# A change to a kernel

A Trainium2 kernel in raw Bass. Each change is traced through the code before it is run; then its result is given, and at the end why.

## The kernel

This version passes the check below. Parts that the changes do not touch are left out, as marked.

~~~python
from contextlib import ExitStack
import concourse.bass as bass
from concourse import mybir
F32 = mybir.dt.float32
BF16 = mybir.dt.bfloat16
I32 = mybir.dt.int32
U32 = mybir.dt.uint32
ALU = mybir.AluOpType
ACT = mybir.ActivationFunctionType
AX = mybir.AxisListType
P = 128
NEG = -1.0e30
MAGIC = 12582912.0
LN_EPS = 1e-5
def decoder_layer(nc, x, ctx_in, w_qkv, w_out, wq, bq, wk, bk, wv, bv, expert_sel, keys, values, out, rows_dram, parts_dram):
    B, S, D = x.shape
    LK, TXT = ctx_in.shape[1:]
    NE, _, ES = keys.shape
    TOPK, HEADS, DH, WIN = 4, 16, 16, 64
    DC = D // P
    TB = S // P
    NT = B * TB
    PAIRS = HEADS // 2
    HC = HEADS // DC
    GP = PAIRS // DC
    NQ = S // WIN
    NG = NQ * DC
    SG = 3
    VC = 2 * DH + 1
    TXT2 = TXT - P
    ROW = D + 2
    SEG = P + B * S
    NTILES = B * S * TOPK // P + NE
    NP2 = NTILES // 2
    RING = 4
    TABLE_STEPS = 14
    PAD_ID = 1 << 20
    with ExitStack() as stack:
        def sb(name, shape, dt=F32):
            return stack.enter_context(nc.sbuf_tensor(name, shape, dt))
        def ps(name):
            return stack.enter_context(nc.psum_tensor(name, [P, 512], F32))
        def sem(name):
            return stack.enter_context(nc.semaphore(name))
        ident = sb("ident", [P, P])
        ident_bf = sb("ident_bf", [P, P], BF16)
        mask = sb("mask", [P, GP, P], BF16)
        mask0 = sb("mask0", [P, GP, WIN], BF16)
        earlier = sb("earlier", [P, P], BF16)
        ones_bf = sb("ones_bf", [P, P], BF16)
        zeros = sb("zeros", [P, NE])
        e_index = sb("e_index", [P, TB * TOPK, NE])
        e_start = sb("e_start", [P, TB, NE])
        row_id = sb("row_id", [P, TB, TOPK], I32)
        eps_col = sb("eps_col", [P, 1])
        pad_rows = sb("pad_rows", [P, ROW])
        wqkv_sb = sb("wqkv_sb", [P, DC, 3 * D])
        wo_sb = sb("wo_sb", [P, 2, D])
        wq_sb = sb("wq_sb", [P, DC, D])
        wk_sb = sb("wk_sb", [P, D])
        wk2_sb = sb("wk2_sb", [TXT2, D])
        wv_sb = sb("wv_sb", [P, D])
        wv2_sb = sb("wv2_sb", [TXT2, D])
        bq_sb = sb("bq_sb", [P, DC])
        bk_sb = sb("bk_sb", [P, DC])
        bv_sb = sb("bv_sb", [LK, D])
        sel_rows = sb("sel_rows", [NE, D])
        sel_t = sb("sel_t", [P, DC, NE])
        keys_sb = sb("keys_sb", [P, NE, DC, ES])
        values_sb = sb("values_sb", [P, NE, D])
        ctx_sb = sb("ctx_sb", [LK, B, TXT])
        ctx_t = sb("ctx_t", [P, B * LK])
# ... lines 73 to 113 left out
        onehot = sb("onehot", [P, TB * TOPK, NE])
        picked = sb("picked", [P, TB, NE], BF16)
        so_far = sb("so_far", [P, NE], BF16)
        place = sb("place", [P, TB, NE])
        prod = sb("prod", [P, TB * TOPK, NE])
# ... lines 119 to 126 left out
        JOBS = ["xt", "q", "k", "v", "at", "op", "x2t", "x1t", "lg", "cq", "rk", "cs", "p2t", "co"]
        LATE = {**{j: 0 for j in ("xt", "q", "k", "v")},
# ... lines 129 to 140 left out
        chain_p = sem("chain_p")
        ln1_step = sem("ln1_step")
        ln2_step = sem("ln2_step")
        topk_step = sem("topk_step")
        slot_step = sem("slot_step")
        ln3_step = sem("ln3_step")
        stats_done = sem("stats_done")
        row_id_done = sem("row_id_done")
# ... lines 149 to 174 left out
        picked_done = sem("picked_done")
        slots_done = sem("slots_done")
        scattered = sem("scattered")
        pads_in = sem("pads_in")
        out_in = sem("out_in")
        def room(t, at, shape):
            flat = t[:].rearrange("p a b -> p (a b)")[:, at:at + shape[0] * shape[1]]
            return flat.rearrange("p (a b) -> p a b", a=shape[0])
        spare = qx[:].rearrange("p n h q -> p (n h q)")
        xs_last = spare[:, 0:TB * TOPK * ROW].rearrange("p (t k r) -> p t k r", t=TB, k=TOPK)
        def xs_of(b):
            return xs_last if isinstance(b, int) and b == B - 1 else xs[:]
        def slot_of(b):
            return slot_last if isinstance(b, int) and b == B - 1 else slot
# ... lines 189 to 206 left out
        counted = sem("counted")
# ... lines 208 to 220 left out
        PR = 4
        QT = 4
# ... lines 223 to 226 left out
        st3 = sb("st3", [P, NT, 6])
        mv3 = sb("mv3", [P, NT, 2])
        ln3 = sb("ln3", [P, 7, NT])
        parts_in = [sem(f"parts_in{i}") for i in range(PR)]
        half_done = sem("half_done")
# ... lines 232 to 238 left out
        def w(eng, s, n):
            if not isinstance(n, int) or n > 0:
                eng.wait_ge(s, n)
            if not isinstance(n, int):
                eng.sem_inc(passed[eng_name(eng)], 1)
        def eng_name(eng):
            return str(eng.engine)
        def bank_free(eng, job, b):
            n = JOBS.index(job)
            last = JOBS[n - 3] if n >= 3 else JOBS[{0: 12, 1: 13, 2: 11}[n]]
            count = b - LATE[last] + (1 if n >= 3 else 0)
            w(eng, freed[last], min(count, B) if isinstance(b, int) else count)
        class Steps:
            def __init__(self, eng, s, per):
                self.eng, self.sem, self.per = eng, s, per
            def begin(self, b):
                self.base, self.n = b * self.per, 0
            def link(self, ins):
                self.n += 1
                ins.then_inc(self.sem, 1)
                self.eng.wait_ge(self.sem, self.base + self.n)
            def end(self):
                assert self.n == self.per, (self.n, self.per)
        def before(g):
            return {0: 2, 1: 2, 2: 5}.get(g, SG)
        def ctx_piece(i):
            return bank_m[(i + 1) % 3]
        def keys_of(qb):
            return (0, WIN) if qb == 0 else (WIN * (qb - 1), P)
# ... lines 268 to 271 left out
        def _(sp):
            def x_of(b):
                return x[bass.ds(b, 1)].rearrange("a (t p) d -> p (a t) d", p=P)
# ... lines 275 to 286 left out
            def load_weights():
                w_heads = w_out.rearrange("(a r d) n -> a d r n", r=2, d=DH)
                for a in range(PAIRS):
                    sp.dma_start(wo_sb[DH * a:DH * a + DH], w_heads[a]).then_inc(weights_in, 16)
                sp.dma_start(xr[:], x_of(0)).then_inc(xr_in, 16)
                sp.dma_start(wq_sb[:], wq.rearrange("(c p) n -> p c n", p=P)).then_inc(weights_in, 16)
                sp.dma_start(bq_sb[:], bq.rearrange("(c p) -> p c", p=P), allow_slow_non_contiguous=True).then_inc(weights_in, 16)
            def spread(b):
                w(sp, freed["q"], b + 1)
                w(sp, s_ready, NG * b)
                for j in range(HC):
                    sp.dma_start(qx[DH * j:DH * j + DH, :, j, :],
                                 qt[DH * j:DH * j + DH, :, :].rearrange("p c (n q) -> p (c n) q", q=WIN)).then_inc(qx_in[j // 2], 16)
                w(sp, freed["v"], b + 1)
                sp.dma_start(vw[0:WIN, 2], vw[WIN:P, 0]).then_inc(vw_in, 16)
                sp.dma_start(vw[WIN:P, 2], vw[0:WIN, 1]).then_inc(vw_in, 16)
            def next_x(b):
                w(sp, done["xt"], b)
                sp.dma_start(xf[:], x_of(b)).then_inc(xf_in, 16)
            def next_residual(b):
                w(sp, freed["op"], b)
                sp.dma_start(xr[:], x_of(b)).then_inc(xr_in, 16)
            def keep_x2(b):
                w(sp, x2_done, TB * (b + 1))
                sp.dma_start(x2_all[:, bass.ds(b * TB, TB), :], xs_of(b)[:, :, 0, 0:D]).then_inc(x2_kept, 16)
            EB = NE // B
            def experts_of(b):
                e = bass.ds(b * EB, EB)
                for c in range(DC):
                    sp.dma_start(keys_sb[:, e, c, :], keys[e, c * P:c * P + P, :].rearrange("e p f -> p e f"))\
                        .then_inc(experts_in, 16)
                sp.dma_start(values_sb[:, e, :], values[e].rearrange("e f v -> f e v")).then_inc(experts_in, 16)
                sp.dma_start(rows_dram.rearrange("(e r) d -> r e d", e=NE)[0:P, e],
                             pad_rows[:].unsqueeze(1).broadcast_to([P, EB, ROW])).then_inc(pads_in, 16)
# ... lines 321 to 329 left out
            experts_of(1)
            with sp.Fori(2, B - 1) as b:
                next_x(b + 1)
                spread(b)
# ... lines 334 to 345 left out
            def rows_of(i, k):
                w(sp, gx_done, i - RING + 1)
                w(sp, ids_kept, i - RING + 1)
                for j in range(2):
                    r = sp.value_load(row_tab[0:1, bass.ds(i * 2 + j, 1)], min_val=0, max_val=(NE - 1) * SEG + SEG - P)
                    sp.dma_start(xg[k][:, j, :], rows_dram[bass.ds(r, P), :]).then_inc(xg_in[k], 16)
            for k in range(RING):
                rows_of(k, k)
            with sp.Fori(1, NP2 // RING) as m:
                for k in range(RING):
                    rows_of(m * RING + k, k)
            for k in range(RING):
                w(sp, y_sent[k], 32 * (NP2 // RING))
            parts = parts_dram.rearrange("(t p k) d -> t p k d", p=P, k=TOPK)
            def parts_of(t, k):
                w(sp, half_done, t - PR + 1)
                sp.dma_start(parts_sb[k], parts[bass.ds(t, 1)].rearrange("a p k d -> (a p) k d")).then_inc(parts_in[k], 16)
            for k in range(PR):
                parts_of(k, k)
            with sp.Fori(1, NT // PR) as m:
                for k in range(PR):
                    parts_of(m * PR + k, k)
# ... lines 368 to 376 left out
        def _(pool):
            count = [0]
            def link(ins):
                count[0] += 1
                ins.then_inc(chain_p, 1)
                w(pool, chain_p, count[0])
# ... lines 383 to 403 left out
            link(pool.memset(zeros[:], 0.0))
            link(pool.memset(so_far[:], 0.0))
            link(pool.memset(eps_col[:], LN_EPS))
            link(pool.iota(e_index[:], pattern=[[0, TB * TOPK], [1, NE]], base=0, channel_multiplier=0,
                           allow_small_or_imprecise_dtypes=True))
# ... lines 409 to 418 left out
            def scatter(b):
                w(pool, slots_done, b + 1)
                for t in range(TB):
                    for k in range(TOPK):
                        n = t * TOPK + k
                        pool.indirect_dma_start(rows_dram, bass.IndirectOffsetOnAxis(ap=slot_of(b)[:, n:n + 1], axis=0),
                                                xs_of(b)[:, t, k, :], None).then_inc(scattered, 16)
            with pool.Fori(0, B - 1) as b:
                scatter(b)
            scatter(B - 1)
            def send(i, k):
                w(pool, y_copied, i + 1)
                for j in range(2):
                    pool.indirect_dma_start(parts_dram, bass.IndirectOffsetOnAxis(ap=id_gate[k][:, j, 0:1].bitcast(U32), axis=0),
                                            yb[k][:, j, :], None, bounds_check=B * S * TOPK - 1,
                                            oob_is_err=False).then_inc(y_sent[k], 16)
            with pool.Fori(0, NP2 // RING) as m:
                for k in range(RING):
                    send(m * RING + k, k)
            def halves(t, k, m):
                w(pool, parts_in[k], m * 16 + 16)
                w(pool, sum_step, t - k % 2 - 2)
                pool.tensor_tensor(out=half[k // 2][:, k % 2, :, :], in0=parts_sb[k][:, 0:2, :], in1=parts_sb[k][:, 2:4, :],
                                   op=ALU.add).then_inc(half_done, 1)
            for k in range(PR):
                halves(k, k, 0)
            with pool.Fori(1, NT // PR) as m:
                for k in range(PR):
                    halves(m * PR + k, k, m)
        @block.tensor
        def _(pe):
            HB = B // 2
# ... lines 451 to 478 left out
            def turn(job, b, src):
                bank_free(pe, job, b)
                for c in range(DC):
                    for t in range(TB):
                        o = job_bank[job][:, c * S + t * P:c * S + t * P + P]
                        last = pe.transpose(o, src(t, c), ident[:])
                last.then_inc(done[job], 1)
            def project(job, b, weights, src):
                bank_free(pe, job, b)
                for c in range(DC):
                    for k in range(DC):
                        last = pe.matmul(job_bank[job][:, c * S:c * S + S], weights(k, c), src[:, k, :],
                                         start=(k == 0), stop=(k == DC - 1))
                last.then_inc(done[job], 1)
            def project_rows(job, b, src, weights):
                bank_free(pe, job, b)
                for t in range(TB):
                    for k in range(DC):
                        last = pe.matmul(job_bank[job][:, t * D:t * D + D], src[:, k, t * P:t * P + P], weights(k),
                                         start=(k == 0), stop=(k == DC - 1))
                last.then_inc(done[job], 1)
# ... lines 500 to 513 left out
            def turn_probs(b, g):
                kw = keys_of(g // DC)[1]
                n = b * NG + g
                pe.wait_ge(exp_done, n + 1)
                w(pe, pt_done, n)
                for a in range(GP):
                    last = pe.transpose(bank_t[0:kw, a * P:a * P + P], pb[g % SG][:, a * kw:a * kw + kw], ident[:])
                last.then_inc(t_done, 1)
# ... lines 522 to 536 left out
            def round_(b, front, tail, late):
# ... lines 538 to 593 left out
                for g in range(3, NG):
# ... lines 595 to 608 left out
                    if late and g == 5:
                        bank_free(pe, "rk", b)
                        pe.wait_ge(picked_done, t2 + 1)
                        o = job_bank["rk"]
                        pe.matmul(o[:, 0:NE], earlier[:], picked[:, 0, :], start=True, stop=False)
                        pe.matmul(o[:, 0:NE], ones_bf[:], so_far[:], start=False, stop=True)
                        pe.matmul(o[:, NE:2 * NE], earlier[:], picked[:, 1, :], start=True, stop=False)
                        pe.matmul(o[:, NE:2 * NE], ones_bf[:], picked[:, 0, :], start=False, stop=False)
                        pe.matmul(o[:, NE:2 * NE], ones_bf[:], so_far[:], start=False, stop=True).then_inc(done["rk"], 1)
                    if not tail:
                        continue
                    if g == 3:
                        pe.wait_ge(x1_done, t1 * TB + TB)
                        turn("x1t", b, lambda t, c: x1[:, t, c * P:c * P + P])
                    if g == 4:
                        pe.wait_ge(freed["x1t"], t1 + 1)
                        project("cq", b, lambda k, c: wq_sb[:, k, c * P:c * P + P], x1t)
                    if g == 5:
                        bank_free(pe, "cs", b)
                        pe.wait_ge(freed["cq"], t1 + 1)
                        for t in range(TB):
                            for k in range(DC):
                                last = pe.matmul(job_bank["cs"][:, t * LK:t * LK + LK], q2t[:, k, t * P:t * P + P],
                                                 k2t[:, k, bass.ds(t1 * LK, LK)], start=(k == 0), stop=(k == DC - 1))
                        last.then_inc(done["cs"], 1)
                    if g == 6:
                        bank_free(pe, "p2t", b)
                        w(pe, freed["cs"], t1 + 1)
                        for t in range(TB):
                            last = pe.transpose(job_bank["p2t"][0:LK, t * P:t * P + P], p2[:, t, :], ident[:])
                        last.then_inc(done["p2t"], 1)
                    if g == 7:
                        bank_free(pe, "co", b)
                        pe.wait_ge(freed["p2t"], t1 + 1)
                        for t in range(TB):
                            last = pe.matmul(job_bank["co"][:, t * D:t * D + D], p2t[:, t, :],
                                             v2[:, bass.ds(t1, 1), :].rearrange("k a d -> k (a d)"), start=True, stop=True)
                        last.then_inc(done["co"], 1)
            pe.wait_ge(ident_ready, 1)
            round_(0, True, False, False)
            pe.wait_ge(ctx_added, B)
            pe.wait_ge(weights_in, 16 * (2 + PAIRS))
            round_(1, True, True, False)
            round_(2, True, True, True)
            with pe.Fori(3, B) as b:
                round_(b, True, True, True)
            round_(B, False, True, True)
            round_(B + 1, False, False, True)
            pe.wait_ge(freed["rk"], B)
            pe.wait_ge(slots_done, B)
            pe.matmul(bank_o[:, 0:NE], ones_bf[:], so_far[:], start=True, stop=True).then_inc(counted, 1)
            pe.wait_ge(table_step, TABLE_STEPS)
            pe.transpose(bank_s[0][0:1, 0:NTILES], tile_col[0:NTILES, 0:1], ident[0:NTILES, 0:NTILES])
            pe.transpose(bank_s[1][0:1, 0:NTILES], tile_col[0:NTILES, 1:2], ident[0:NTILES, 0:NTILES]).then_inc(turned, 1)
            pe.wait_ge(tables, 2)
            pe.wait_ge(experts_in, 16 * 12)
            bank_x, bank_h, bank_y = bank_s, [bank_t, bank_m[0]], bank_m[1:]
            def tiles(s, k):
                if not isinstance(s, int) or s < NP2:
                    i, u = s, k % 2
                    pe.wait_ge(xg_in[k], (s - k) * 8 + 32)
                    w(pe, gx_copied, i - 1)
                    for j in range(2):
                        for c in range(DC):
                            last = pe.transpose(bank_x[u][:, (j * DC + c) * P:(j * DC + c) * P + P],
                                                xg[k][:, j, c * P:c * P + P], ident[:])
                    last.then_inc(gx_done, 1)
                if not isinstance(s, int) or 1 <= s <= NP2:
                    i, u = s - 1, (k + 1) % 2
                    pe.wait_ge(gx_copied, i + 1)
                    pe.wait_ge(weights_ready, i + 1)
                    w(pe, h_ready, i - 1)
                    for j in range(2):
                        for c in range(DC):
                            last = pe.matmul(bank_h[u][:, j * P:j * P + P],
                                             expert_keys[u][:].rearrange("p j (c f) -> p j c f", c=DC)[:, j, c, :],
                                             xgt[u][:, j, c, :], start=(c == 0), stop=(c == DC - 1))
                    last.then_inc(h_done, 1)
                if not isinstance(s, int) or 2 <= s <= NP2 + 1:
                    i, u = s - 2, k % 2
                    pe.wait_ge(h_ready, i + 1)
                    w(pe, y_copied, i - 1)
                    for j in range(2):
                        last = pe.matmul(bank_y[u][:, j * D:j * D + D], ht[u][:, j, :],
                                         expert_values[(k - 2) % RING][:, j, :], start=True, stop=True)
                    last.then_inc(y_done, 1)
            for s in range(RING):
                tiles(s, s)
            with pe.Fori(1, NP2 // RING) as m:
                for k in range(RING):
                    tiles(m * RING + k, k)
            for s in range(NP2, NP2 + 2):
                tiles(s, s % RING)
        @block.scalar
        def _(act):
            def exps(b, g):
                kw = keys_of(g // DC)[1]
                n = b * NG + g
                act.wait_ge(sub_done, n + 1)
                act.activation(pb[g % SG][:, 0:GP * kw], pb[g % SG][:, 0:GP * kw], ACT.Exp, scale=DH ** -0.5)\
                    .then_inc(exp_done, 1)
            def probs_copy(b, g):
                kw = keys_of(g // DC)[1]
                n = b * NG + g
                act.wait_ge(t_done, n + 1)
                w(act, pv_done, n - 1)
                act.activation(pt[g % 2][0:kw, :], bank_t[0:kw, :], ACT.Copy).then_inc(pt_done, 1)
            def evict(job, t, dst, src=None):
                act.wait_ge(done[job], t + 1)
                act.activation(dst, job_bank[job][:, 0:DC * S] if src is None else src, ACT.Copy).then_inc(freed[job], 1)
            def rstd(which, t, mv, buf):
                act.wait_ge(var_done[which], t * TB + TB)
                act.activation(buf[:, 1, :], mv[:, :, 1], ACT.Ln, bias=eps_col[:]).then_inc(ln_done[which], 1)
                act.wait_ge(ln_done[which], t + 1)
                act.activation(buf[:, 2, :], buf[:, 1, :], ACT.Exp, scale=-0.5).then_inc(rstd_done[which], 1)
            def round_(b, front, tail, late):
                t1, t2 = b - 1, b - 2
                if front:
                    w(act, done["v"], b)
                    evict("xt", b, xt[:].rearrange("p c s -> p (c s)"))
                if tail:
                    probs_copy(t1, NG - 2)
                if front:
                    w(act, s_ready, b * NG)
                    evict("q", b, qt[:].rearrange("p c s -> p (c s)"))
                if late:
                    rstd(1, t2, mv2, lnv2)
                if tail:
                    probs_copy(t1, NG - 1)
                    evict("at", t1, att_t[:].rearrange("p r (n i) -> p n r i", n=NQ),
                          job_bank["at"][:].rearrange("p (n r i) -> p n r i", n=NQ, r=2))
                if front:
                    exps(b, 0)
                if tail:
                    rstd(0, t1, mv1, lnv)
                if front:
                    exps(b, 1)
                if late:
                    evict("x2t", t2, x2t[:].rearrange("p c s -> p (c s)"))
                if front:
                    probs_copy(b, 0)
                    exps(b, 2)
                for g in range(3, NG):
                    if front:
                        probs_copy(b, g - 2)
                        exps(b, g)
                    if late and g == 4:
                        act.wait_ge(done["lg"], t2 + 1)
                        act.activation(ex[:].rearrange("p t e -> p (t e)"), job_bank["lg"][:, 0:TB * NE], ACT.Exp, scale=-1.0)\
                            .then_inc(freed["lg"], 1)
                    if not tail:
                        continue
                    if g == 3:
                        evict("x1t", t1, x1t[:].rearrange("p c s -> p (c s)"))
                    if g == 4:
                        act.wait_ge(done["cq"], t1 + 1)
                        for c in range(DC):
                            ins = act.activation(q2t[:, c, :], job_bank["cq"][:, c * S:c * S + S], ACT.Identity,
                                                 bias=bq_sb[:, c:c + 1])
                        ins.then_inc(freed["cq"], 1)
                    if g == 5:
                        act.wait_ge(cneg_done, t1 + 1)
                        for t in range(TB):
                            ins = act.activation(p2[:, t, :], job_bank["cs"][:, t * LK:t * LK + LK], ACT.Exp,
                                                 bias=cneg[:, t:t + 1], scale=D ** -0.5, accum_out=csum[:, t:t + 1])
                        ins.then_inc(freed["cs"], 1)
                    if g == 6:
                        evict("p2t", t1, p2t[:].rearrange("k t p -> k (t p)"), job_bank["p2t"][0:LK, 0:TB * P])
# ... lines 777 to 780 left out
            round_(2, True, True, True)
            with act.Fori(3, B) as b:
                round_(b, True, True, True)
            round_(B, False, True, True)
            round_(B + 1, False, False, True)
            w(act, tables, 2)
            def weights_of(i, k):
                w(act, h_done, i - 1)
                w(act, y_done, i - RING + 1)
                for j in range(2):
                    e = act.value_load(exp_tab[0:1, bass.ds(i * 2 + j, 1)], min_val=0, max_val=NE - 1)
                    act.activation(expert_keys[k % 2][:, j, :],
                                   keys_sb[:, bass.ds(e, 1), :, :].rearrange("p a c f -> p (a c f)"), ACT.Copy)
                    ins = act.activation(expert_values[k][:, j, :],
                                         values_sb[:, bass.ds(e, 1), :].rearrange("p a v -> p (a v)"), ACT.Copy)
                ins.then_inc(weights_ready, 1)
            for k in range(RING):
                weights_of(k, k)
            with act.Fori(1, NP2 // RING) as m:
                for k in range(RING):
                    weights_of(m * RING + k, k)
            def last_rstd(q):
                f = slice(QT * q, QT * q + QT)
                act.wait_ge(var3_done, QT * q + QT)
                act.activation(ln3[:, 0, f], mv3[:, f, 1], ACT.Ln, bias=eps_col[:]).then_inc(rstd3_done, 1)
                act.wait_ge(rstd3_done, 2 * q + 1)
                act.activation(ln3[:, 1, f], ln3[:, 0, f], ACT.Exp, scale=-0.5).then_inc(rstd3_done, 1)
            def last_rows(q):
                act.wait_ge(shift_done, q + 1)
                for t in range(QT * q, QT * q + QT):
                    act.activation(x2_all[:, t, :], x2_all[:, t, :], ACT.Identity, scale=ln3[:, 5, t:t + 1],
                                   bias=ln3[:, 6, t:t + 1]).then_inc(out_ready, 1)
            for q in range(NT // QT):
                last_rstd(q)
# ... lines 815 to 817 left out
        def _(dve):
            HB = B // 2
            dve.memset(qx[:], 0.0).then_inc(qx_cleared, 1)
            def keep_context():
                dve.wait_ge(ctx_turned, 1)
                for h in range(2):
                    f = slice(h * HB * LK, (h + 1) * HB * LK)
                    dve.tensor_copy(ctx_t[:, f], bank_s[1 + h][:, 0:HB * LK]).then_inc(ctx_kept, 1)
                    dve.tensor_copy(ctx2_t[:, f], [bank_t, bank_o][h][0:TXT2, 0:HB * LK]).then_inc(ctx_kept, 1)
                dve.tensor_copy(sel_t[:].rearrange("p c e -> p (c e)"), bank_s[1][:, HB * LK:HB * LK + DC * NE]).then_inc(ctx_kept, 1)
                dve.wait_ge(ctx_loaded, 16 * 8)
            def add_bias(i):
                dve.wait_ge(ctx_made, i + 1)
                bank = ctx_piece(i)
                if i < B // 2:
                    dve.tensor_tensor(out=v2[:, 2 * i:2 * i + 2, :], in0=bank[0:LK, :].rearrange("k (n d) -> k n d", n=2),
                                      in1=bv_sb[:].unsqueeze(1).broadcast_to([LK, 2, D]), op=ALU.add).then_inc(ctx_added, 1)
                else:
                    c, h = (i - B // 2) // 2, i % 2
                    dve.tensor_scalar(k2t[:, c, h * HB * LK:(h + 1) * HB * LK], bank[:, 0:HB * LK],
                                      bk_sb[:, c:c + 1], None, ALU.add).then_inc(ctx_added, 1)
            def soft_max(b, g):
                kw = keys_of(g // DC)[1]
                n = b * NG + g
                s3 = bank_s[g % SG][:, 0:GP * kw].rearrange("p (a j) -> p a j", a=GP)
                dve.wait_ge(s_ready, n + 1)
                dve.tensor_reduce(mx[g % SG][:], s3, AX.X, ALU.max).then_inc(mx_done, 1)
                w(dve, t_done, n - before(g) + 1)
                dve.wait_ge(mx_done, n + 1)
                dve.tensor_tensor(out=pb[g % SG][:, 0:GP * kw].rearrange("p (a j) -> p a j", a=GP), in0=s3,
                                  in1=mx[g % SG][:].unsqueeze(2).broadcast_to([P, GP, kw]), op=ALU.subtract)\
                    .then_inc(sub_done, 1)
            def normalise(b, g):
                qb, c = g // DC, g % DC
                n = b * NG + g
                o3 = bank_o[:, 0:GP * VC].rearrange("p (a v) -> p a v", a=GP)
                dve.wait_ge(pv_done, n + 1)
                dve.reciprocal(rs[g % 2][:], o3[:, :, 2 * DH]).then_inc(rs_done, 1)
                if g == 0:
                    w(dve, done["at"], b)
                dve.wait_ge(rs_done, n + 1)
                a3 = att[:, qb, c * GP * DH:(c + 1) * GP * DH].rearrange("p (a d) -> p a d", a=GP)
                for h in range(2):
                    q = slice(WIN * h, WIN * h + WIN)
                    dve.tensor_tensor(out=a3[q], in0=o3[q, :, h * DH:h * DH + DH],
                                      in1=rs[g % 2][q].unsqueeze(2).broadcast_to([WIN, GP, DH]), op=ALU.mult)\
                        .then_inc(norm_done, 1)
            ln1 = Steps(dve, ln1_step, TB + 4)
            ln2 = Steps(dve, ln2_step, 2 * TB + 4)
            tk = Steps(dve, topk_step, 10)
            sl = Steps(dve, slot_step, 4)
            def statistics(steps, which, r, st, mv, buf):
                for t in range(TB):
                    ins = dve.bn_stats(st[:, t, :], r[:, t, :])
                    if t == TB - 1:
                        steps.link(ins)
                    else:
                        ins.then_inc(steps.sem, 1)
                        steps.n += 1
                w(dve, steps.sem, steps.base + steps.n)
                for t in range(TB):
                    dve.bn_aggr(mv[:, t, :], st[:, t, :]).then_inc(var_done[which], 1)
            def sharpen(steps, which, t, mv, buf):
                dve.wait_ge(rstd_done[which], t + 1)
                steps.link(dve.tensor_scalar(buf[:, 0, :], mv[:, :, 1], LN_EPS, None, ALU.add))
                steps.link(dve.tensor_tensor(out=buf[:, 3, :], in0=buf[:, 2, :], in1=buf[:, 2, :], op=ALU.mult))
                steps.link(dve.scalar_tensor_tensor(out=buf[:, 4, :], in0=buf[:, 3, :], scalar=-0.5, in1=buf[:, 0, :],
                                                    op0=ALU.mult, op1=ALU.mult))
                steps.link(dve.scalar_tensor_tensor(out=buf[:, 5, :], in0=buf[:, 4, :], scalar=1.5, in1=buf[:, 2, :],
                                                    op0=ALU.add, op1=ALU.mult))
            def out_residual(t1):
                ln1.begin(t1)
                dve.wait_ge(done["op"], t1 + 1)
                dve.wait_ge(xr_in, t1 * 16 + 16)
                dve.tensor_tensor(out=r1[:].rearrange("p t d -> p (t d)"), in0=job_bank["op"][:],
                                  in1=xr[:].rearrange("p t d -> p (t d)"), op=ALU.add).then_inc(freed["op"], 1)
                dve.wait_ge(freed["op"], t1 + 1)
                statistics(ln1, 0, r1, st1, mv1, lnv)
            def layer_norm1(t1):
                sharpen(ln1, 0, t1, mv1, lnv)
                w(dve, done["x1t"], t1)
                for t in range(TB):
                    ins = dve.tensor_scalar(x1[:, t, :], r1[:, t, :], mv1[:, t, 0:1], lnv[:, 5, t:t + 1],
                                            ALU.subtract, ALU.mult)
                    ins.then_inc(x1_done, 1)
                ln1.n += 2
            def cross_max(t1):
                dve.wait_ge(done["cs"], t1 + 1)
                dve.tensor_reduce(cmx[:], job_bank["cs"][:, 0:TB * LK].rearrange("p (t k) -> p t k", t=TB), AX.X,
                                  ALU.max).then_inc(cmx_done, 1)
                dve.wait_ge(cmx_done, t1 + 1)
                dve.tensor_scalar(cneg[:], cmx[:], -(D ** -0.5), None, ALU.mult).then_inc(cneg_done, 1)
            def cross_residual(t1):
                ln2.begin(t1)
                dve.wait_ge(freed["cs"], t1 + 1)
                ln2.link(dve.reciprocal(crec[:], csum[:]))
                dve.wait_ge(done["co"], t1 + 1)
                for t in range(TB):
                    ins = dve.scalar_tensor_tensor(out=r2[:, t, :], in0=job_bank["co"][:, t * D:t * D + D],
                                                   scalar=crec[:, t:t + 1], in1=x1[:, t, :], op0=ALU.mult, op1=ALU.add)
                    if t == TB - 1:
                        ins.then_inc(freed["co"], 1)
                    else:
                        ins.then_inc(ln2.sem, 1)
                        ln2.n += 1
                dve.wait_ge(freed["co"], t1 + 1)
                dve.wait_ge(ln2.sem, ln2.base + ln2.n)
                statistics(ln2, 1, r2, st2, mv2, lnv2)
            def layer_norm2(t2):
                ln2.begin(t2)
                ln2.n = 2 * TB
                sharpen(ln2, 1, t2, mv2, lnv2)
                ln2.end()
                if not isinstance(t2, int) or t2 < B - 1:
                    w(dve, scattered, t2 * (16 * TB * TOPK))
                    w(dve, x2_kept, t2 * 16)
                    w(dve, done["x2t"], t2)
                for t in range(TB):
                    dve.tensor_scalar(xs_of(t2)[:, t, :, 0:D], r2[:, t, :].unsqueeze(1).broadcast_to([P, TOPK, D]),
                                      mv2[:, t, 0:1], lnv2[:, 5, t:t + 1], ALU.subtract, ALU.mult).then_inc(x2_done, 1)
            def top_experts(t2):
                tk.begin(t2)
                dve.wait_ge(freed["lg"], t2 + 1)
                tk.link(dve.tensor_scalar(ex1[:], ex[:], 1.0, None, ALU.add))
                tk.link(dve.reciprocal(gates[:], ex1[:]))
                w(dve, tk.sem, tk.base + tk.n)
                for t in range(TB):
                    ins = dve.max(top_v[:, t, :], gates[:, t, :])
                    if t == TB - 1:
                        tk.link(ins)
                    else:
                        ins.then_inc(tk.sem, 1)
                        tk.n += 1
                w(dve, tk.sem, tk.base + tk.n)
                for t in range(TB):
                    ins = dve.max_index(top_i[:, t, :], top_v[:, t, :], gates[:, t, :])
                    if t == TB - 1:
                        tk.link(ins)
                    else:
                        ins.then_inc(tk.sem, 1)
                        tk.n += 1
                tk.link(dve.tensor_copy(top_f[:], top_i[:, :, 0:TOPK]))
                tk.link(dve.tensor_tensor(out=onehot[:], in0=e_index[:],
                                          in1=top_f[:].rearrange("p t k -> p (t k)").unsqueeze(2).broadcast_to([P, TB * TOPK, NE]),
                                          op=ALU.is_equal))
                with nc.allow_low_precision("zeros and ones"):
                    dve.tensor_reduce(picked[:], onehot[:].rearrange("p (t k) e -> p t e k", t=TB), AX.X, ALU.add)\
                        .then_inc(picked_done, 1)
                dve.tensor_copy(xs_of(t2)[:, :, :, D + 1:D + 2], top_v[:, :, 0:TOPK].unsqueeze(3)).then_inc(tk.sem, 1)
                tk.n += 1
                tk.link(dve.tensor_copy(xs_of(t2)[:, :, :, D:D + 1].bitcast(I32), row_id[:].unsqueeze(3)))
                dve.tensor_scalar(row_id[:], row_id[:], S * TOPK, None, ALU.add).then_inc(row_id_done, 1)
                tk.end()
            def rows(t2):
                sl.begin(t2)
                dve.wait_ge(done["rk"], t2 + 1)
                dve.tensor_tensor(out=place[:].rearrange("p t e -> p (t e)"), in0=job_bank["rk"][:, 0:TB * NE],
                                  in1=e_start[:].rearrange("p t e -> p (t e)"), op=ALU.add).then_inc(freed["rk"], 1)
                dve.wait_ge(freed["rk"], t2 + 1)
                with nc.allow_low_precision("small whole numbers"):
                    sl.link(dve.tensor_tensor(out=so_far[:], in0=so_far[:], in1=picked[:, 0, :], op=ALU.add))
                    sl.link(dve.tensor_tensor(out=so_far[:], in0=so_far[:], in1=picked[:, 1, :], op=ALU.add))
                sl.link(dve.tensor_tensor(out=prod[:].rearrange("p (t k) e -> p t k e", t=TB),
                                          in0=onehot[:].rearrange("p (t k) e -> p t k e", t=TB),
                                          in1=place[:].unsqueeze(2).broadcast_to([P, TB, TOPK, NE]), op=ALU.mult))
                sl.link(dve.tensor_reduce(slot_f[:], prod[:], AX.X, ALU.add))
                dve.tensor_copy(slot_of(t2)[:], slot_f[:]).then_inc(slots_done, 1)
                sl.end()
            def round_(b, front, tail, late):
                t1, t2 = b - 1, b - 2
                first = isinstance(b, int) and b == 0
                if tail:
                    normalise(t1, NG - 3)
                    normalise(t1, NG - 2)
                if front:
                    dve.wait_ge(done["k"], b + 1)
                    dve.tensor_copy(kt[:].rearrange("p c s -> p (c s)"), job_bank["k"][:]).then_inc(freed["k"], 1)
                if tail:
                    normalise(t1, NG - 1)
                if front:
                    if first:
                        dve.wait_ge(consts, 1)
                    dve.wait_ge(done["v"], b + 1)
                    w(dve, vw_in, b * 32)
                    dve.tensor_copy(vw[:, 0:TB, :, 0:2 * DH],
                                    job_bank["v"][:].rearrange("p (t a v) -> p t a v", t=TB, a=PAIRS)).then_inc(freed["v"], 1)
                if first:
                    keep_context()
                if late:
                    layer_norm2(t2)
                if front:
                    soft_max(b, 0)
                if first:
                    add_bias(0)
                if tail:
                    out_residual(t1)
                if front:
                    soft_max(b, 1)
                if first:
                    add_bias(1)
                if front:
                    soft_max(b, 2)
                if tail:
                    layer_norm1(t1)
                if first:
                    add_bias(2)
                for g in range(3, NG):
                    if front:
                        soft_max(b, g)
                        normalise(b, g - 3)
                    if first:
                        add_bias(g)
                    if late and g == 4:
                        top_experts(t2)
                    if late and g == 6:
                        rows(t2)
                    if tail and g == 5:
                        cross_max(t1)
                    if tail and g == 7:
                        cross_residual(t1)
            round_(0, True, False, False)
            round_(1, True, True, False)
            round_(2, True, True, True)
            with dve.Fori(3, B) as b:
                round_(b, True, True, True)
            round_(B, False, True, True)
            round_(B + 1, False, False, True)
            tb = Steps(dve, table_step, TABLE_STEPS)
            tb.begin(0)
            dve.wait_ge(counted, 1)
            counts = bank_o[:, 0:NE]
            tb.link(dve.tensor_scalar(tiles_of[:], counts, (P - 1) / 2, 1.0 / P, ALU.add, ALU.mult))
            tb.link(dve.tensor_scalar(tiles_of[:], tiles_of[:], MAGIC, None, ALU.add))
            tb.link(dve.tensor_scalar(tiles_of[:], tiles_of[:], MAGIC, None, ALU.subtract))
            tb.link(dve.tensor_tensor_scan(tiles_end[:], tiles_of[:], zeros[:], 0.0, ALU.add, ALU.add))
            tb.link(dve.tensor_scalar(ended[:], tiles_end[:], tile_no[:, 0:1], None, ALU.is_le))
            tb.link(dve.tensor_tensor(out=tiles_of[:], in0=tiles_end[:], in1=tiles_of[:], op=ALU.subtract))
            tb.link(dve.tensor_scalar(tiles_of[:], tiles_of[:], tile_no[:, 0:1], None, ALU.is_le))
            tb.link(dve.tensor_tensor(out=its_expert[:], in0=tiles_of[:], in1=ended[:], op=ALU.subtract))
            tb.link(dve.tensor_tensor(out=tile_at[:], in0=counts, in1=e_start[:, 0, :], op=ALU.add))
            tb.link(dve.scalar_tensor_tensor(out=tile_at[:], in0=tiles_end[:], scalar=-float(P), in1=tile_at[:],
                                             op0=ALU.mult, op1=ALU.add))
            tb.link(dve.scalar_tensor_tensor(out=tile_row[:], in0=tile_at[:], scalar=tile_no[:, 1:2], in1=its_expert[:],
                                             op0=ALU.add, op1=ALU.mult))
            tb.link(dve.tensor_tensor(out=tile_exp[:], in0=e_index[:, 0, :], in1=its_expert[:], op=ALU.mult))
            tb.link(dve.tensor_reduce(tile_col[:, 0:1], tile_row[:], AX.X, ALU.add))
            tb.link(dve.tensor_reduce(tile_col[:, 1:2], tile_exp[:], AX.X, ALU.add))
            tb.end()
            dve.wait_ge(turned, 1)
            dve.tensor_copy(row_tab[:], bank_s[0][0:1, 0:NTILES]).then_inc(tables, 1)
            dve.tensor_copy(exp_tab[:], bank_s[1][0:1, 0:NTILES]).then_inc(tables, 1)
            def tiles(s, k):
                u = k % 2
                if not isinstance(s, int) or s < NP2:
                    dve.wait_ge(gx_done, s + 1)
                    w(dve, h_done, s - 1)
                    dve.tensor_copy(xgt[u].rearrange("p j c f -> p (j c f)"), bank_s[u][:]).then_inc(gx_copied, 1)
                if not isinstance(s, int) or 1 <= s <= NP2:
                    i, u = s - 1, (k + 1) % 2
                    dve.wait_ge(h_done, i + 1)
                    w(dve, y_done, i - 1)
                    dve.tensor_scalar(ht[u][:].rearrange("p j t -> p (j t)"), [bank_t, bank_m[0]][u][:, 0:2 * P], 0.0, None,
                                      ALU.max).then_inc(h_ready, 1)
                if not isinstance(s, int) or s >= 2:
                    i, q = s - 2, (k - 2) % RING
                    dve.wait_ge(y_done, i + 1)
                    w(dve, ids_kept, i + 1)
                    for j in range(2):
                        ins = dve.tensor_scalar(yb[q][:, j, :], bank_m[1 + k % 2][:, j * D:j * D + D], id_gate[q][:, j, 1:2], None,
                                                ALU.mult)
                    ins.then_inc(y_copied, 1)
                if not isinstance(s, int) or s < NP2:
                    dve.wait_ge(xg_in[k], (s - k) * 8 + 32)
                    w(dve, y_sent[k], (s - k) * 8)
                    dve.tensor_copy(id_gate[k][:].bitcast(I32), xg[k][:, :, D:D + 2].bitcast(I32)).then_inc(ids_kept, 1)
            for s in range(RING):
                tiles(s, s)
            with dve.Fori(1, NP2 // RING) as m:
                for k in range(RING):
                    tiles(m * RING + k, k)
            for s in range(NP2, NP2 + 2):
                tiles(s, s % RING)
            l3 = Steps(dve, ln3_step, 4)
            def sums(t):
                par = t // 2 % 2
                dve.wait_ge(half_done, t + 2)
                dve.tensor_tensor(out=quarter[par][:], in0=half[par][:, :, 0, :], in1=half[par][:, :, 1, :], op=ALU.add)\
                    .then_inc(sum_step, 1)
                dve.wait_ge(sum_step, t + 1)
                dve.tensor_tensor(out=x2_all[:, t:t + 2, :], in0=quarter[par][:], in1=x2_all[:, t:t + 2, :], op=ALU.add)\
                    .then_inc(sum_step, 1)
                dve.wait_ge(sum_step, t + 2)
                for i in range(t, t + 2):
                    dve.bn_stats(st3[:, i, :], x2_all[:, i, :]).then_inc(stats_done, 1)
            def variance(q):
                dve.wait_ge(stats_done, QT * q + QT)
                for t in range(QT * q, QT * q + QT):
                    dve.bn_aggr(mv3[:, t, :], st3[:, t, :]).then_inc(var3_done, 1)
            def scale_and_shift(q):
                f = slice(QT * q, QT * q + QT)
                l3.begin(q)
                dve.wait_ge(var3_done, QT * q + QT)
                dve.wait_ge(rstd3_done, 2 * q + 2)
                l3.link(dve.tensor_scalar(ln3[:, 2, f], mv3[:, f, 1], LN_EPS, None, ALU.add))
                l3.link(dve.tensor_tensor(out=ln3[:, 3, f], in0=ln3[:, 1, f], in1=ln3[:, 1, f], op=ALU.mult))
                l3.link(dve.scalar_tensor_tensor(out=ln3[:, 4, f], in0=ln3[:, 3, f], scalar=-0.5, in1=ln3[:, 2, f],
                                                 op0=ALU.mult, op1=ALU.mult))
                l3.link(dve.scalar_tensor_tensor(out=ln3[:, 5, f], in0=ln3[:, 4, f], scalar=1.5, in1=ln3[:, 1, f],
                                                 op0=ALU.add, op1=ALU.mult))
                l3.end()
                dve.scalar_tensor_tensor(out=ln3[:, 6, f], in0=mv3[:, f, 0], scalar=-1.0, in1=ln3[:, 5, f],
                                         op0=ALU.mult, op1=ALU.mult).then_inc(shift_done, 1)
            dve.wait_ge(x2_kept, 16 * B)
            for q in range(NT // QT):
                for t in range(QT * q, QT * q + QT, 2):
                    sums(t)
                variance(q)
                if q > 0:
                    scale_and_shift(q - 1)
            scale_and_shift(NT // QT - 1)
            dve.wait_ge(shift_done, NT // QT)
            for t in range(NT - QT, NT):
                dve.tensor_scalar(x2_all[:, t, :], x2_all[:, t, :], ln3[:, 5, t:t + 1], ln3[:, 6, t:t + 1],
                                  ALU.mult, ALU.add).then_inc(last_ready, 1)
_INS = ["x", "ctx_768", "L0_attn_W_qkv", "L0_attn_W_out", "L0_xattn_Wq", "L0_xattn_bq", "L0_xattn_Wk", "L0_xattn_bk",
        "L0_xattn_Wv", "L0_xattn_bv", "L0_ffn_expert_sel", "L0_ffn_keys", "L0_ffn_values"]
def kernel(**inputs):
    import numpy as np
    import concourse.bacc as bacc
    from concourse.bass_utils import run_bass_kernel_spmd as run
    nc = bacc.Bacc("TRN2", target_bir_lowering=False, num_devices=1)
    arrays, args = {}, []
    for name in _INS:
        a = np.ascontiguousarray(inputs[name])
        arrays[f"in_{name}"] = a
        args.append(nc.dram_tensor(f"in_{name}", a.shape, mybir.dt.from_np(a.dtype), kind="ExternalInput").ap())
    b, s, d = inputs["x"].shape
    n_experts = inputs["L0_ffn_expert_sel"].shape[0]
    out = nc.dram_tensor("out", (b, s, d), F32, kind="ExternalOutput").ap()
    rows = nc.dram_tensor("rows", (n_experts * (P + b * s), d + 2), F32, kind="Internal").ap()
    parts = nc.dram_tensor("parts", (b * s * 4, d), F32, kind="Internal").ap()
    decoder_layer(nc, *args, out, rows, parts)
# ... lines 1160 to 1162 left out
~~~

## The check

Each version is built for the chip and then run in the instruction-level simulator with its race detector on. The run must end, and the outputs must be finite and agree with the reference within bounds. A version can fail by a data race, a semaphore race, a deadlock, NaN or inf, wrong values, a read of memory that it has not written, or a refusal by the build. The simulator fills memory that was never written with NaN and refuses most reads of bytes that still belong to an earlier tile.

## Change 1, to the kernel above

~~~diff
--- before.py
+++ after.py
@@ -33,6 +33,7 @@
     NTILES = B * S * TOPK // P + NE
     NP2 = NTILES // 2
     RING = 4
+    UNROLL = 2 * RING
     TABLE_STEPS = 14
     PAD_ID = 1 << 20
     with ExitStack() as stack:
@@ -692,11 +693,11 @@
                         last = pe.matmul(bank_y[u][:, j * D:j * D + D], ht[u][:, j, :],
                                          expert_values[(k - 2) % RING][:, j, :], start=True, stop=True)
                     last.then_inc(y_done, 1)
-            for s in range(RING):
-                tiles(s, s)
-            with pe.Fori(1, NP2 // RING) as m:
-                for k in range(RING):
-                    tiles(m * RING + k, k)
+            for s in range(UNROLL):
+                tiles(s, s % RING)
+            with pe.Fori(1, NP2 // UNROLL) as m:
+                for k in range(UNROLL):
+                    tiles(m * UNROLL + k, k % RING)
             for s in range(NP2, NP2 + 2):
                 tiles(s, s % RING)
         @block.scalar
@@ -862,8 +863,8 @@
                     dve.tensor_tensor(out=a3[q], in0=o3[q, :, h * DH:h * DH + DH],
                                       in1=rs[g % 2][q].unsqueeze(2).broadcast_to([WIN, GP, DH]), op=ALU.mult)\
                         .then_inc(norm_done, 1)
-            ln1 = Steps(dve, ln1_step, TB + 4)
-            ln2 = Steps(dve, ln2_step, 2 * TB + 4)
+            ln1 = Steps(dve, ln1_step, TB + 3)
+            ln2 = Steps(dve, ln2_step, 2 * TB + 3)
             tk = Steps(dve, topk_step, 10)
             sl = Steps(dve, slot_step, 4)
             def statistics(steps, which, r, st, mv, buf):
@@ -879,9 +880,9 @@
                     dve.bn_aggr(mv[:, t, :], st[:, t, :]).then_inc(var_done[which], 1)
             def sharpen(steps, which, t, mv, buf):
                 dve.wait_ge(rstd_done[which], t + 1)
-                steps.link(dve.tensor_scalar(buf[:, 0, :], mv[:, :, 1], LN_EPS, None, ALU.add))
-                steps.link(dve.tensor_tensor(out=buf[:, 3, :], in0=buf[:, 2, :], in1=buf[:, 2, :], op=ALU.mult))
-                steps.link(dve.scalar_tensor_tensor(out=buf[:, 4, :], in0=buf[:, 3, :], scalar=-0.5, in1=buf[:, 0, :],
+                steps.link(dve.scalar_tensor_tensor(out=buf[:, 3, :], in0=mv[:, :, 1], scalar=LN_EPS, in1=buf[:, 2, :],
+                                                    op0=ALU.add, op1=ALU.mult))
+                steps.link(dve.scalar_tensor_tensor(out=buf[:, 4, :], in0=buf[:, 3, :], scalar=-0.5, in1=buf[:, 2, :],
                                                     op0=ALU.mult, op1=ALU.mult))
                 steps.link(dve.scalar_tensor_tensor(out=buf[:, 5, :], in0=buf[:, 4, :], scalar=1.5, in1=buf[:, 2, :],
                                                     op0=ALU.add, op1=ALU.mult))
@@ -974,14 +975,14 @@
                 dve.tensor_tensor(out=place[:].rearrange("p t e -> p (t e)"), in0=job_bank["rk"][:, 0:TB * NE],
                                   in1=e_start[:].rearrange("p t e -> p (t e)"), op=ALU.add).then_inc(freed["rk"], 1)
                 dve.wait_ge(freed["rk"], t2 + 1)
-                with nc.allow_low_precision("small whole numbers"):
-                    sl.link(dve.tensor_tensor(out=so_far[:], in0=so_far[:], in1=picked[:, 0, :], op=ALU.add))
-                    sl.link(dve.tensor_tensor(out=so_far[:], in0=so_far[:], in1=picked[:, 1, :], op=ALU.add))
                 sl.link(dve.tensor_tensor(out=prod[:].rearrange("p (t k) e -> p t k e", t=TB),
                                           in0=onehot[:].rearrange("p (t k) e -> p t k e", t=TB),
                                           in1=place[:].unsqueeze(2).broadcast_to([P, TB, TOPK, NE]), op=ALU.mult))
                 sl.link(dve.tensor_reduce(slot_f[:], prod[:], AX.X, ALU.add))
                 dve.tensor_copy(slot_of(t2)[:], slot_f[:]).then_inc(slots_done, 1)
+                with nc.allow_low_precision("small whole numbers"):
+                    sl.link(dve.tensor_tensor(out=so_far[:], in0=so_far[:], in1=picked[:, 0, :], op=ALU.add))
+                    sl.link(dve.tensor_tensor(out=so_far[:], in0=so_far[:], in1=picked[:, 1, :], op=ALU.add))
                 sl.end()
             def round_(b, front, tail, late):
                 t1, t2 = b - 1, b - 2
@@ -1090,14 +1091,14 @@
                     dve.wait_ge(xg_in[k], (s - k) * 8 + 32)
                     w(dve, y_sent[k], (s - k) * 8)
                     dve.tensor_copy(id_gate[k][:].bitcast(I32), xg[k][:, :, D:D + 2].bitcast(I32)).then_inc(ids_kept, 1)
-            for s in range(RING):
-                tiles(s, s)
-            with dve.Fori(1, NP2 // RING) as m:
-                for k in range(RING):
-                    tiles(m * RING + k, k)
+            for s in range(UNROLL):
+                tiles(s, s % RING)
+            with dve.Fori(1, NP2 // UNROLL) as m:
+                for k in range(UNROLL):
+                    tiles(m * UNROLL + k, k % RING)
             for s in range(NP2, NP2 + 2):
                 tiles(s, s % RING)
-            l3 = Steps(dve, ln3_step, 4)
+            l3 = Steps(dve, ln3_step, 3)
             def sums(t):
                 par = t // 2 % 2
                 dve.wait_ge(half_done, t + 2)
@@ -1118,9 +1119,9 @@
                 l3.begin(q)
                 dve.wait_ge(var3_done, QT * q + QT)
                 dve.wait_ge(rstd3_done, 2 * q + 2)
-                l3.link(dve.tensor_scalar(ln3[:, 2, f], mv3[:, f, 1], LN_EPS, None, ALU.add))
-                l3.link(dve.tensor_tensor(out=ln3[:, 3, f], in0=ln3[:, 1, f], in1=ln3[:, 1, f], op=ALU.mult))
-                l3.link(dve.scalar_tensor_tensor(out=ln3[:, 4, f], in0=ln3[:, 3, f], scalar=-0.5, in1=ln3[:, 2, f],
+                l3.link(dve.scalar_tensor_tensor(out=ln3[:, 3, f], in0=mv3[:, f, 1], scalar=LN_EPS, in1=ln3[:, 1, f],
+                                                 op0=ALU.add, op1=ALU.mult))
+                l3.link(dve.scalar_tensor_tensor(out=ln3[:, 4, f], in0=ln3[:, 3, f], scalar=-0.5, in1=ln3[:, 1, f],
                                                  op0=ALU.mult, op1=ALU.mult))
                 l3.link(dve.scalar_tensor_tensor(out=ln3[:, 5, f], in0=ln3[:, 4, f], scalar=1.5, in1=ln3[:, 1, f],
                                                  op0=ALU.add, op1=ALU.mult))
~~~

### Trace

1. The hunks, in order.
 - `UNROLL = 2 * RING` is a new constant, 8.
 - PE `tiles`: eight static trips, then `Fori(1, NP2 // UNROLL)` with ring index `k % RING`.
 - `ln1` and `ln2` each shrink by one step per round (`ln1_step`, `ln2_step`).
 - `sharpen`: `buf[:, 0, :]` is no longer written, and two ops become one `scalar_tensor_tensor` into `buf[:, 3, :]`.
 - `rows`: the two `so_far` adds move behind the `slots_done` increment (`slot_step`, `so_far`, `picked`).
 - DVE `tiles`: the same unroll as on PE.
 - `l3` shrinks from 4 to 3 steps, and `scale_and_shift` gets the same fusion, leaving `ln3[:, 2, f]` unwritten.

2. Sizes. `picked[:, 1, :]` and the two matmul groups of "rk" give TB = 2, so S = 256. HEADS * DH = 256 gives D = 256, so DC = 2. WIN = 64 gives NQ = 4 and NG = 8. `add_bias` runs for i = 0..7, and its else branch needs four values of i for c in 0..1, so B // 2 + 4 = 8 and B = 8. NTILES = 8 * 256 * 4 / 128 + NE = 64 + NE, so NP2 = 32 + NE / 2. The printed lines do not give NE.

3. PE and DVE unroll. Is the bank parity kept? Inside `tiles(s, k)` the parities come from `k % 2`, `(k + 1) % 2` and `(k - 2) % RING`. For s = 5 the call is `tiles(5, 1)`: u = 1 as before. `xg_in[1]` is awaited at (5 - 1) * 8 + 32 = 64, the second pair of 32, which is right. For m = 1, k = 7: s = 15, ring slot 3, wait (15 - 3) * 8 + 32 = 128, the fourth pair. Right.
 The static trips s = 4..7 now take the integer branches. `s < NP2`, `1 <= s <= NP2` and `s >= 2` all hold, so the work equals that of the old dynamic trips. `w` with an int emits the wait but no `sem_inc(passed[...])`; the old dynamic trips emitted both. The readers of `passed`, if any, are in lines left out.

4. Does the unrolled loop cover all tiles? It covers s = 0..8 * (NP2 // 8) - 1. With NE = 16, NP2 = 40 and the count is exact: m = 1..4, last s = 39, then the tail 40 and 41. With NE = 8, NP2 = 36: the loop ends at s = 31, s = 32..35 are skipped, and the tail starts at 36. Pool's `send` would then wait for `y_copied` values never reached. NE is not settled by the printed lines, so this stays conditional. Whatever NE is, this part lies after the routing tables.

5. `ln1` count. `out_residual` begins at t1 * 5. `statistics` adds TB = 2, and `sharpen` now links three, reaching 5 = TB + 3. Real increments per round are 2 + 3 = 5, so the base for t1 = 1 is 5, matching the semaphore. `ln1.n += 2` in `layer_norm1` touches only the Python count, and no `end` follows it. Closed.

6. `ln2` count. `reciprocal` links 1, the first residual adds 1, statistics adds 2: 4 = 2 * TB. `layer_norm2` sets `ln2.n = 4`, links three, and `end` asserts 7 = 2 * 2 + 3. Closed. For `l3`: three links per q, per = 3, and q = 1 starts at base 3. Closed too.

7. The fused arithmetic. Old: e = v + eps, r² , (-0.5 r²) e, (that + 1.5) r. New: buf3 = (v + eps) r, buf4 = (-0.5 buf3) r, buf5 = (buf4 + 1.5) r. The Newton step is the same up to rounding. Are the operands ready? `buf[:, 2, :]` is covered by `rstd_done[which]`. `mv` was written by `bn_aggr`, which increments `var_done`; ScalarE waits for t * TB + TB of it before `Ln`, and DVE then waits for `rstd_done`, so the order is carried through. In `scale_and_shift`, `var3_done` is waited for directly and `rstd3_done` covers row 1. No printed line reads the dropped row 0 or `ln3[:, 2, f]`. All operands are SBUF fp32, legal for VectorE.

8. `rows(t2)` in a middle round, t2 = 3. `sl.begin` sets base 12. After `freed["rk"]` reaches 4, `prod` links to 13 and `slot_f` to 14. The `tensor_copy` increments `slots_done` to 4, and then the adds link to 15 and 16. `sl.end()` still sees 4. Does the copy now lack an order against a `slot_f` or `slot` write? The copy writes only `slot`, the adds write only `so_far`, and `slot_f` is read after its own link wait. Closed.

9. Can PE's "rk" for t2 + 1 read `so_far` too early? It waits for `picked_done` >= t2 + 2, an increment made in the next `top_experts`. DVE issues that only after waiting for `slot_step` past both adds. Ordered. The other direction: DVE waits for `done["rk"]` before adding, so PE's reads of `so_far` and `picked` are over. Closed.

10. The last trip, t2 = 7. In round_(9), DVE does `prod`, `slot_f`, the copy with `.then_inc(slots_done, 1)` reaching 8, and only then writes `so_far += picked[:, 0, :]` and `so_far += picked[:, 1, :]`, with `slot_step` going to 31 and 32. PE, after its own round_(9), runs
 `pe.wait_ge(freed["rk"], B)`
 `pe.wait_ge(slots_done, B)`
 `pe.matmul(bank_o[:, 0:NE], ones_bf[:], so_far[:], ...).then_inc(counted, 1)`.
 `freed["rk"]` = 8 comes from the `place` add, before `prod`. `slots_done` = 8 comes from the slot copy. Neither covers the two adds any more; previously both were linked before the copy. Does another PE wait cover them? There is none on `slot_step` between round_(9) and the matmul; no later `picked_done` exists; `table_step` is waited for only after this matmul and itself depends on `counted`. The engines run independent streams ordered only by semaphores, as the Trainium skill's architecture page states. The read of `so_far` and the two DVE writes are therefore unordered.

11. Consequence on values: the counts could miss up to 256 tokens' picks of the last batch, making `tiles_of` too small. The race itself is present on every schedule, since no wait closes it.

12. Ranking. First comes the unordered pair on `so_far`, met at the final count matmul, before any table or tile work. The uncovered remainder of the unroll would need an NP2 not divisible by 8, is unsettled, and lies later. Wrong counts would be an effect of the race. The fused Newton step and the step counts hold. The forecast is a data race on `so_far` between VectorE's adds and TensorE's last `ones_bf` matmul.

Verdict before the run: it fails with a data race (chance of passing: 4 in 100).

### Result

The version failed with a data race.

~~~text
RaceCondition: Single-core race (core 0)
READ(so_far) without proper synchronization with prior op WRITE(so_far) which is DVE instruction #685, but this READ is only synchronized with DVE instructions through #684.
Prior Instruction I-3841 : DVE TensorTensor out=[dt.bfloat16@so_far_set:[[32, 128], [1, 32]]] in=[dt.bfloat16@so_far_set:[[32, 128], [1, 32]], dt.bfloat16@picked_set:[[64, 128], [1, 32]]] op=AluOpType.add  update:S[slot_step]++1
Current Instruction I-1930 :  PE Matmult wait:S[slots_done]>=8 out=[dt.float32@bank_o_set:[[512, 128], [1, 32]]] in=[dt.bfloat16@so_far_set:[[32, 128], [1, 32]], dt.bfloat16@ones_bf_set:[[128, 128], [1, 128]]] start_tensor_calc=True stop_tensor_calc=True tile_size=(128, 128) tile_position=(0, 0)  update:S[counted]++1
~~~

## Trying a fix

Step 10 found it: the matmul counting `so_far`, released at `slots_done` >= 8, reaches DVE only through #684, while the second `so_far` add is #685 and increments `slot_step`. PE needs `slot_step` at 4 * 8 = 32; this keeps `slots_done` ahead of the adds.

~~~diff
--- before.py
+++ after.py
@@ -658,4 +658,5 @@
             pe.wait_ge(freed["rk"], B)
             pe.wait_ge(slots_done, B)
+            pe.wait_ge(slot_step, 4 * B)
             pe.matmul(bank_o[:, 0:NE], ones_bf[:], so_far[:], start=True, stop=True).then_inc(counted, 1)
             pe.wait_ge(table_step, TABLE_STEPS)
~~~

`slot_step` reaches 32 only when the last add completes, and DVE performs that add without needing `counted`, so the wait closes the race and cannot deadlock. The 32-element rows in the message give NE = 32 and NP2 = 48, which 8 divides, so the unrolled loops cover every tile. The remaining risk is a fault the race hid, such as the `passed` increments dropped by the four extra static trips, whose readers, if any, are not printed. Chance of passing: 88 in 100.

The patched version passed the check.

The run confirms that waiting for `slot_step` at 32 closes the race, though the patched version was not run on a chip. The patch cures the fault and keeps the early `slots_done`; moving the adds back ahead of the copy would undo that hunk. The statement before the run that "the second `so_far` add is #685" is not borne out: #685 directly follows #684, likely the copy, so it is likely the first add. No hunk was tested alone.

## Why change 1 failed

The deciding rule is that engines order only through semaphores, stated on the Trainium skill's architecture page. In the original order both adds were linked before the copy, so `slots_done` covered them. Earlier rounds stay safe through `picked_done`, incremented after DVE has waited for both adds.

A chip could be harmed too: PE may read `so_far` before either add lands, giving too small counts and possibly wrong routing tables (not run).

The trace in hindsight. The forecast was right. Step 10 decided it by asking which increment covers the last two adds. Step 9 correctly separates the earlier rounds, protected by `picked_done`, from the last.

Steps 2 and 4 left NE open because its shape is not printed. The message settles it: `so_far` has rows of 32, so NE = 32 and NP2 = 32 + 16 = 48. The unrolled loop then runs m = 1 to 5, ends at s = 47, and meets the tail at 48, so the conditional remainder is no fault. Step 3 left possible readers of `passed` to the left-out lines; the patched version keeps that unroll unchanged and passed.

To carry over. When writes are moved behind an instruction whose semaphore increment another engine waits on, check every waiter of that semaphore, the one after the final round above all, for reads or writes of the moved writes' buffer that no other wait orders after them.
